# A change to a kernel

A Trainium2 kernel in raw Bass. Each change is traced through the code before it is run; then its result is given, and at the end why.

## The inputs

From the reference program:

~~~python
kernel_name = 'mk_conv_seq_d4_conv_nchw256_r4_854a8d'
~~~

The reference program's inputs, by name, type and shape:

~~~text
x: float32 [8, 64, 32, 32]
L0_conv_ln1_scale: float32 [64]
L0_conv_ln1_bias: float32 [64]
L0_conv_w_qkv: float32 [64, 192]
L0_conv_b_qkv: float32 [192]
L0_conv_w_proj: float32 [64, 64]
L0_conv_b_proj: float32 [64]
L0_conv_rel_bias_table: float32 [225, 8]
L0_conv_ln2_scale: float32 [64]
L0_conv_ln2_bias: float32 [64]
L0_conv_w_mlp1: float32 [64, 256]
L0_conv_b_mlp1: float32 [256]
L0_conv_w_mlp2: float32 [256, 64]
L0_conv_b_mlp2: float32 [64]
L1_conv_bias: float32 [64]
L1_conv_up_filter: float32 [12, 12]
L1_conv_down_filter: float32 [12, 12]
L2_conv_W_in: float32 [8, 32]
L2_conv_W_x: float32 [16, 33]
L2_conv_W_dt: float32 [1, 16]
L2_conv_b_dt: float32 [16]
L2_conv_A_logs: float32 [16, 16]
L2_conv_Ds: float32 [16]
L2_conv_W_out: float32 [16, 8]
L2_conv_gn_w: float32 [64]
L2_conv_gn_b: float32 [64]
L3_conv_ln_w: float32 [64]
L3_conv_ln_b: float32 [64]
L3_conv_skip_scale: float32 [1]
L3_conv_proj_w: float32 [64, 64]
L3_conv_proj_b: float32 [64]
L3_conv_in_w: float32 [64, 16]
L3_conv_conv_w: float32 [32, 1, 4]
L3_conv_conv_b: float32 [32]
L3_conv_xproj_w: float32 [36, 32]
L3_conv_dt_w: float32 [32, 4]
L3_conv_dt_b: float32 [32]
L3_conv_A_log: float32 [32, 16]
L3_conv_Dp: float32 [32]
L3_conv_out_w: float32 [16, 32]
L3_conv_fc1_w: float32 [256, 64]
L3_conv_fc1_b: float32 [256]
L3_conv_fc2_w: float32 [64, 256]
L3_conv_fc2_b: float32 [64]
~~~

## The kernel

This version passes the check below. Parts that the changes do not touch are left out, as marked.

~~~python
from contextlib import ExitStack
import numpy as np
import concourse.bass as bass
from concourse import mybir
F32 = mybir.dt.float32
F32R = mybir.dt.float32r
ALU = mybir.AluOpType
ACT = mybir.ActivationFunctionType
AX = mybir.AxisListType
ds = bass.ds
B, C, H, W = 8, 64, 32, 32
P = 128
# ... lines 13 to 15 left out
COLS = BL * HW
N = 512
CHUNKS = COLS // N
WS = 8
HEADS = 8
HD = C // HEADS
WIN = WS * WS
# ... lines 23 to 40 left out
TOK = 8
# ... lines 42 to 49 left out
def wait(eng, sem, value):
    if isinstance(value, int) and value <= 0:
        return
    eng.wait_ge(sem, value)
def live(p, n):
    return not isinstance(p, int) or 0 <= p < n
# ... lines 56 to 125 left out
    sel = np.zeros((P, 16, P), np.float32)
    seln = np.zeros((P, 8, P), np.float32)
    ysel = np.zeros((P, 4, 32), np.float32)
# ... lines 129 to 145 left out
    inw, xp, cw = i["L3_conv_in_w"], i["L3_conv_xproj_w"], i["L3_conv_conv_w"]
# ... lines 147 to 178 left out
class Scope:
    def __init__(self, nc, ctx):
        self.nc, self.ctx = nc, ctx
    def sb(self, name, shape, dt=F32):
        return self.ctx.enter_context(self.nc.sbuf_tensor(name, shape, dt))
    def banks(self, name, n, shape=(P, N), dt=F32):
        return [self.ctx.enter_context(self.nc.psum_tensor(f"{name}{k}", list(shape), dt)) for k in range(n)]
    def sem(self, name):
        return self.nc.alloc_semaphore(name=name)
def fetch(nc, ctx, dram, groups, tag=""):
# ... lines 189 to 192 left out
        def _(sp):
            for group in groups:
                at, width = layout(CONST[group])
                t, loaded = m.sb(f"k_{group}{tag}", [P, width]), m.sem(f"k_{group}{tag}_in")
                sp.dma_start(t[:], dram["pack_" + group]).then_inc(loaded, 16)
                found[group] = {name: t[:, lo:hi] for name, (lo, hi) in at.items()}, loaded
    return found
def layernorm(nc, consts, tag, src, dst, scale_name, bias_name, arrived=None):
    with ExitStack() as ctx:
        m = Scope(nc, ctx)
        c, const_in = consts["ln"]
# ... lines 204 to 208 left out
        block = ctx.enter_context(nc.Block())
        @block.tensor
        def _(pe):
            pe.wait_ge(const_in, 16)
            for n in range(CHUNKS + 2):
                if n < CHUNKS:
                    if arrived is not None:
                        pe.wait_ge(arrived[n * N // HW], 16 * HALVES)
                    wait(pe, norm_done, n - DEEP + 1)
                    pe.matmul(center[n % DEEP][:], c["center"], src[:, n * N:(n + 1) * N], start=True,
                              stop=True).then_inc(centered, 1)
                if n >= 2:
                    k = n - 2
                    pe.wait_ge(squared, k + 1)
                    wait(pe, logged, k - DEEP + 1)
                    pe.matmul(var[k % DEEP][:], c["mean"], square[:, k % DEEP], start=True,
                              stop=True).then_inc(var_done, 1)
        @block.scalar
        def _(act):
            act.preload_act_table_set("natural_log_exp_and_others")
            for n in range(CHUNKS + 2):
                if n < CHUNKS:
                    act.wait_ge(centered, n + 1)
                    wait(act, var_done, n - DEEP + 1)
                    act.activation(square[:, n % DEEP], center[n % DEEP][:], ACT.Square).then_inc(squared, 1)
                if n >= 2:
                    k = n - 2
                    act.wait_ge(var_done, k + 1)
                    act.activation(lnv[:, k % 2], var[k % DEEP][:], ACT.Ln, bias=LN_EPS).then_inc(logged, 1)
                    act.wait_ge(logged, k + 1)
                    wait(act, norm_done, k - DEEP + 1)
                    act.activation(rstd[:, k % DEEP], lnv[:, k % 2], ACT.Exp, scale=-0.5).then_inc(rstd_done, 1)
        @block.vector
        def _(dve):
            dve.wait_ge(const_in, 16)
            for n in range(CHUNKS):
                dve.wait_ge(rstd_done, n + 1)
                dve.wait_ge(squared, n + 1)
                dve.tensor_tensor(normed[:, n % 2], center[n % DEEP][:], rstd[:, n % DEEP],
                                  ALU.mult).then_inc(norm_done, 1)
                dve.wait_ge(norm_done, n + 1)
                dve.tensor_scalar(dst[:, n * N:(n + 1) * N], normed[:, n % 2], c[scale_name], c[bias_name],
                                  ALU.mult, ALU.add).then_inc(out_done, 1)
# ... lines 252 to 256 left out
def mlp(nc, consts, tag, group, src, resid, dst, out=None):
    with ExitStack() as ctx:
        m = Scope(nc, ctx)
        c, const_in = consts[group]
        hidden, act_out, total = m.banks(tag + "hid", 4), m.sb(tag + "gelu", [P, 2, 4, N]), m.banks(tag + "tot", 2)
        bias = m.sb(tag + "bias", [P, 1])
# ... lines 263 to 266 left out
        block = ctx.enter_context(nc.Block())
        @block.sync
        def _(sp):
            if out is not None:
                for n in range(CHUNKS):
                    sp.wait_ge(res_done, n + 1)
                    bl, at = n * N // HW, n * N % HW
                    for h in range(HALVES):
                        sp.dma_start(out[h * BL + bl, :, at:at + N],
                                     dst[h * C:(h + 1) * C, n * N:(n + 1) * N]).then_inc(stored, 16)
                sp.wait_ge(stored, 16 * HALVES * CHUNKS)
        @block.tensor
        def _(pe):
# ... lines 280 to 300 left out
        def _(act):
            act.wait_ge(const_in, 16)
            act.activation(w1[:, 0], c["w1"], ACT.Copy).then_inc(w1_hi, 1)
            def high(n):
                wait(act, hid_done, 4 * (n - 1))
                for h in range(HALVES):
                    split(act, src[:, n * N:(n + 1) * N], parts[:, n % 2, h], h, False).then_inc(hi_done, 1)
            high(0)
            for n in range(CHUNKS):
                if n + 1 < CHUNKS:
                    high(n + 1)
                wait(act, tot_done, n - 1)
                for unit in range(4):
                    k = unit % 2
                    act.wait_ge(hid_done, 4 * n + unit + 1)
                    act.activation(act_out[:, n % 2, unit], hidden[unit][:], ACT.Gelu,
                                   bias=c["b1"][:, k:k + 1]).then_inc(gelu_done, 1)
        @block.vector
        def _(dve):
# ... lines 320 to 338 left out
def attention(nc, consts, dram, xn, x):
    with ExitStack() as ctx:
        m = Scope(nc, ctx)
        c, const_in = consts["attn"]
        rel = m.sb("relrow", [P, WIN, HEADS])
        bias = m.sb("relbias", [P, HEADS, WIN])
# ... lines 345 to 356 left out
        rel_in, bias_done, zeroed = (m.sem("a_" + x) for x in ("rel", "bias", "zeroed"))
# ... lines 358 to 362 left out
        LAG_V, LAG_K, LAG_S, LAG_E, LAG_T, LAG_TO, LAG_O, LAG_N, LAG_Y = 3, 3, 4, 5, 6, 6, 7, 8, 9
        UN, PEEL = 8, 16
        block = ctx.enter_context(nc.Block())
# ... lines 366 to 368 left out
        def _(sp):
            for half in range(HALVES):
                for ny in range(WS):
                    at = half * WIN + ny * WS
                    src = dram["rel"][0:1, 0:1]
                    src = bass.AP(src.tensor, ny * REL * HEADS, [[HEADS, WS], [REL * HEADS, WS], [1, WS * HEADS]])
                    sp.dma_start(rel[at:at + WS].rearrange("p (a b) h -> p a (b h)", a=WS), src).then_inc(rel_in, 16)
        @block.scalar
        def _(act):
# ... lines 378 to 407 left out
        def _(pe):
# ... lines 409 to 479 left out
        def _(dve):
# ... lines 481 to 485 left out
            def body(s, u):
# ... lines 487 to 528 left out
                if (u - LAG_Y) % R == R - 1 and live(p, PAIRS):
                    dve.wait_ge(y_done, p + 1)
                    cols = ds((p + 1 - R) * WIN, ROWCOLS)
                    dve.scalar_tensor_tensor(out=x[:, cols], in0=ps_y[:, 0:ROWCOLS], scalar=c["bp"], in1=x[:, cols],
                                             op0=ALU.add, op1=ALU.add).then_inc(x_done, R)
            skewed(dve, PAIRS, UN, PEEL, body)
        @block.gpsimd
        def _(pool):
            pool.memset(qs[:], 0.0).then_inc(zeroed, 1)
            pool.wait_ge(const_in, 16)
            def body(s, u):
                p = s - LAG_K
                if live(p, PAIRS):
# ... lines 542 to 544 left out
                    pool.tensor_tensor(keys[:, b],
                                       ks[:, par, None, w * WIN:(w + 1) * WIN].to_broadcast([P, HEADS, WIN]),
                                       c["kmask"][:, :, None].to_broadcast([P, HEADS, WIN]),
                                       ALU.mult).then_inc(keys_done, 1)
                p = s - LAG_S
                if live(p, PAIRS):
                    b = (u - LAG_S) % 2
                    pool.wait_ge(top_done, p + 1)
# ... lines 553 to 562 stand in the diff
        lin, rect, act_y = (m.sb(t, [P, 2, N]) for t in ("lin", "rect", "acty"))
        act_parts = m.sb("actparts", [P, 3, 2, N], F32R)
        tile_out, tile_tok = m.sb("tileout", [P, 2, N]), m.sb("tiletok", [P, 2, N])
        ps_up, ps_down, ps_t = m.banks("psup", 3), m.banks("psdown", 3), m.banks("pstr", 2)
        band_hi, band_lo, tp_done, pos_hi, tp_out, act_hi = (
# ... lines 568 to 573 stand in the diff
        block = ctx.enter_context(nc.Block())
        @block.tensor
        def _(pe):
            pe.wait_ge(const_in, 16)
# ... lines 578 to 584 left out
            def product(bank, way, k, parts, first, last):
                for n, (of_band, of_data) in enumerate(((0, 0), (0, 1), (1, 0))):
                    mm = pe.matmul(bank[:], band_parts[:, way, of_band, k * P:(k + 1) * P], parts[:, of_data],
                                   start=(first and n == 0), stop=(last and n == 2))
# ... lines 589 to 603 left out
            def back(t):
# ... lines 605 to 628 left out
        def _(act):
# ... lines 630 to 666 left out
        def _(dve):
            def put(t):
                dve.wait_ge(back_done, t + 1)
                dve.tensor_copy(x.rearrange("p (b t n) -> p t b n", b=BL, n=P)[:, t],
                                ps_t[0][:].rearrange("p (b n) -> p b n", b=BL)).then_inc(x_done, 1)
            for t in range(TILES):
                dve.wait_ge(pos_hi, t + 1)
                dve.tensor_tensor(pos[:, t, 1], ps_t[t % 2][:], pos[:, t, 0].bitcast(F32),
                                  ALU.subtract).then_inc(tp_out, 1)
            def low(j):
                dve.wait_ge(act_hi, j + 1)
                wait(dve, acc_done, j - 2)
                dve.tensor_tensor(act_parts[:, j % 3, 1], act_y[:, j % 2], act_parts[:, j % 3, 0].bitcast(F32),
                                  ALU.subtract).then_inc(act_done, 1)
            for j in range(UPB):
                dve.wait_ge(lin_done, j + 1)
                dve.scalar_tensor_tensor(out=rect[:, j % 2], in0=lin[:, j % 2], scalar=SLOPE, in1=lin[:, j % 2],
                                         op0=ALU.mult, op1=ALU.max).then_inc(rect_done, 1)
                dve.wait_ge(rect_done, j + 1)
                wait(dve, act_done, j - 1)
                dve.tensor_scalar(act_y[:, j % 2], rect[:, j % 2], CLAMP, -CLAMP, ALU.min,
# ... lines 688 to 693 stand in the diff
            low(UPB - 1)
            for t in range((UPB - 1 - KM - LAG - 2) // BLK + 1, TILES):
                put(t)
        @block.gpsimd
        def _(pool):
            for way in range(2):
                pool.wait_ge(band_hi, way + 1)
                pool.tensor_tensor(band_parts[:, way, 1], bands[way], band_parts[:, way, 0].bitcast(F32),
# ... lines 702 to 719 stand in the diff
    def on_vector(dve):
        dve.tensor_scalar(low[:], c["alog"], AMAX, None, ALU.min).then_inc(low_done, 1)
        dve.wait_ge(grown_done, 1)
        dve.tensor_scalar(neg[:], grown[:], -1.0, None, ALU.mult).then_inc(neg_done, 1)
    def on_scalar(act):
        act.wait_ge(low_done, 1)
        act.activation(grown[:], low[:], ACT.Exp).then_inc(grown_done, 1)
        act.wait_ge(neg_done, 1)
    return neg, on_vector, on_scalar
UNITS = 128
UNROLL2, PEEL2 = 16, 16
def skewed2(eng, body):
    for s in range(PEEL2):
        body(s, s)
    with eng.Fori(0, (UNITS - PEEL2) // UNROLL2) as r:
        for u in range(UNROLL2):
            body(r * UNROLL2 + (PEEL2 + u), u)
    for s in range(UNITS, UNITS + PEEL2):
        body(s, s % UNROLL2)
def scan2(nc, consts, x, xt, y, selr, ysel):
    with ExitStack() as ctx:
        m = Scope(nc, ctx)
        c, const_in = consts["l2"]
        NPX, PX = 2 * N // TOK, N // TOK
        wdt, bdt2, wskip = m.sb("s_wdtb", [P, P]), m.sb("s_bdt2", [P, 1]), m.sb("s_wskip", [P, HALVES, P])
        xp = m.sb("s_xp", [P, N])
        delta, du = m.sb("s_delta", [P, N]), m.sb("s_du", [P, N])
        ex, one, ln = (m.sb("s_" + t, [P, N]) for t in ("ex", "one", "ln"))
        negid = m.sb("s_negid", [P, P], F32R)
        parts_b, parts_c, parts_d, parts_u = (m.sb("s_parts" + t, [P, 2, 2, N], F32R) for t in "bcdu")
        fore, aft = m.sb("s_fore", [P, 2, NPX, TOK]), m.sb("s_aft", [P, 2, NPX, TOK])
        ahead, back = (m.sb("s_" + t, [P, 4, 2 * N]) for t in ("ahead", "back"))
        prod = m.sb("s_prod", [P, 2, 2 * N])
        bs, cs = m.sb("s_bs", [P, 2, 2, N]), m.sb("s_cs", [P, 4, 2, N])
        ps_d, ps_u, feed = (m.banks("s_p" + t, 1, (P, 2 * N))[0] for t in ("d", "u", "feed"))
        ps_m, ps_y = (m.banks("s_p" + t, 1)[0] for t in "my")
        ready, zeroed = (m.sem("s_" + t) for t in ("ready", "zeroed"))
        xp_ps, xp_done, dt_ps, b_ps, c_ps, away_done, relu_done, ex_done, one_done, ln_done, grown_done, off_done, \
            log_done, delta_done, du_done, b_rest, c_rest = (m.sem("s_" + t) for t in (
                "xpps", "xpd", "dtps", "bps", "cps", "awayd", "relud", "exd", "oned", "lnd", "grownd", "offd",
                "logd", "deltad", "dud", "brest", "crest"))
        hi_d, hi_u, hi_b, hi_c, lo_d, lo_u, lo_b, lo_c = (
            m.sem("s_" + t) for t in ("hid", "hiu", "hib", "hic", "lod", "lou", "lob", "loc"))
        d_ps, fore_done, aft_done, u_rep, fed, ahead_done, back_done, prod_done, b_rep, b_copied, c_rep, \
# ... lines 764 to 769 stand in the diff
        block = ctx.enter_context(nc.Block())
        def place(u):
            u %= UNROLL2
# ... lines 773 to 779 stand in the diff
                        rows = slice(image // 4 * 64, image // 4 * 64 + 64)
                        mm = pe.matmul(bank, selr[rows, sel * P:(sel + 1) * P], parts[rows, part], start=(part == 0),
                                       stop=(part == 1), tile_position=(image // 4 * 64, 0))
                return mm
            def body(s, u):
                k, par, gi = u % 8, u // 8, s - u % 8
                p, v = s - LAG_D, u - LAG_D
                if live(p, UNITS):
                    half, j, g = place(v)
                    if v % 8 == 0:
                        pe.wait_ge(lo_u, p + 8)
                    wait(pe, fed, p)
                    spread((ps_u[:, 0:N], ps_u[:, N:2 * N]), (2 * j + g, 2 * j + 8 + g), (j, j + 4),
                           parts_u[:, half]).then_inc(u_rep, 1)
                if k in (3, 4) and live(s, UNITS):
# ... lines 795 to 797 left out
                if live(p, UNITS):
                    if v % 8 == 0:
                        pe.wait_ge(lo_d, p + 8)
                    wait(pe, fore_done, p)
                    wait(pe, aft_done, p)
                    spread((ps_d[:, 0:N], ps_d[:, N:2 * N]), (2 * j + g, 2 * j + 8 + g), (j, j + 4),
                           parts_d[:, half]).then_inc(d_ps, 1)
                q, w = s - LAG_B, u - LAG_B
                def states(i):
# ... lines 807 to 809 left out
                    if i == 1:
                        pe.wait_ge((b_copied, c_copied)[second], q - second + 1)
                    else:
                        if isinstance(q, int) and q == 0:
                            pe.wait_ge(lo_c, 8)
                        if 1 <= k <= 4 and live(s, UNITS):
                            pe.wait_ge((xp_done, relu_done, lo_b, lo_c)[k - 1], gi + 8)
                        if second:
                            pe.wait_ge(b_copied, q + 1)
                        else:
                            wait(pe, c_copied, q)
                    image = j + 4 * i
                    for part in range(2):
                        mm = pe.matmul(ps_m[:], selr[:, (16 + image) * P:(17 + image) * P],
                                       (parts_b, parts_c)[second][:, half, part], start=(part == 0), stop=(part == 1))
                    mm.then_inc((b_rep, c_rep)[second], 1)
                if live(q, UNITS):
                    states(0)
                o = s - LAG_Y
                if live(o, UNITS):
                    _, j, g = place(u - LAG_Y)
                    if (u - LAG_Y) % 8 == 0:
                        wait(pe, y_done, o)
                        off = 8 * o if isinstance(o, int) else o * 8
                        for h in range(HALVES):
# ... lines 835 to 841 stand in the diff
                            mm = pe.matmul(ps_y[quad * 32:(quad + 1) * 32].rearrange(
                                               "p (b h n) -> p h b n", h=HALVES, n=PX)[:, j % 2, j // 2::2],
                                           ysel[:, (2 * odd + g) * 32:(2 * odd + g + 1) * 32],
                                           terms[:, 2 * quad + odd], start=False, stop=(odd == 1 and g == 1),
                                           tile_position=(0, quad * 32), skip_group_check=True)
                    mm.then_inc(y_part, 1)
                if live(q, UNITS):
                    states(1)
                if k < 4 and live(s, UNITS):
                    if live(q, UNITS):
                        if w % 2:
                            pe.wait_ge(c_copied, q + 1)
                        else:
                            pe.wait_ge(b_copied, q + 2)
                    if k == 0:
# ... lines 857 to 862 stand in the diff
                        pe.wait_ge(relu_done, gi + 8)
                        pe.matmul(ps_m[:], c["wb"], xp[:], start=True, stop=True).then_inc(b_ps, 8)
                    if k == 3:
                        pe.wait_ge(lo_b, gi + 8)
                        pe.matmul(ps_m[:], c["wc"], xp[:], start=True, stop=True).then_inc(c_ps, 8)
            skewed2(pe, body)
        @block.scalar
# ... lines 870 to 878 stand in the diff
                    off = (o - 7) * 8
                    act.activation(y[:].rearrange("p h (b n) -> p b h n", n=HW)[:, :, :, ds(off, PX)],
                                   ps_y[:].rearrange("p (b h n) -> p b h n", h=HALVES, n=PX),
                                   ACT.Copy).then_inc(y_done, 8)
                p, v = s - LAG_D, u - LAG_D
                q, w = s - LAG_B, u - LAG_B
                rates = ps_d[:].rearrange("p (n t) -> p n t", t=TOK)
                def states(i):
                    second, buf = w % 2, w % (4 + 4 * (w % 2)) // 2
                    if live(q, UNITS):
                        act.wait_ge((b_rep, c_rep)[second], q - second + i + 1)
                        if second:
                            wait(act, prod_done, q - 7)
                        else:
                            wait(act, fed, q - 2)
                        act.activation((bs, cs)[second][:, buf, i], ps_m[:],
                                       ACT.Copy).then_inc((b_copied, c_copied)[second], 1)
                if k in (3, 4) and live(s, UNITS):
                    act.wait_ge((b_rest, c_rest)[k - 3], gi + 8)
                    act.activation((parts_b, parts_c)[k - 3][:, par, 1], ps_m[:],
                                   ACT.Copy).then_inc((lo_b, lo_c)[k - 3], 8)
                if live(p, UNITS):
                    b, g = v % 2, place(v)[2]
                    act.wait_ge(d_ps, p + 1)
                    wait(act, ahead_done, p - 1)
                    act.activation(fore[:, b, :, 1:], rates[:, :, 1:], ACT.Exp,
                                   scale=aneg[:, g:g + 1]).then_inc(fore_done, 1)
                states(0)
                if live(p, UNITS):
# ... lines 908 to 913 stand in the diff
                if k == 0:
                    act.wait_ge(xp_ps, gi + 8)
                    wait(act, c_ps, gi)
                    wait(act, du_done, gi)
                    act.activation(xp[:].rearrange("p (n t) -> p n t", t=TOK),
                                   ps_m[:].rearrange("p (t n) -> p n t", t=TOK), ACT.Copy).then_inc(xp_done, 8)
                if k == 1:
                    act.wait_ge(dt_ps, gi + 8)
                    wait(act, delta_done, gi)
                    act.activation(ex[:], ps_m[:], ACT.Abs, bias=bdt2[:, 0:1]).then_inc(away_done, 8)
                    wait(act, du_done, gi)
                    wait(act, hi_d, gi)
                    wait(act, lo_d, gi)
# ... lines 927 to 954 stand in the diff
            dve.wait_ge(const_in, 16)
            dve.tensor_scalar(wdt[:], c["wdt"], c["wx0"], None, ALU.mult).then_inc(ready, 1)
            dve.tensor_scalar(bdt2[:], c["bdt"], 2.0, None, ALU.mult).then_inc(ready, 1)
            for h in range(HALVES):
                dve.scalar_tensor_tensor(out=wskip[:, h], in0=c["wxp"][:, h * P:(h + 1) * P], scalar=2.0,
                                         in1=c["dskrow"], op0=ALU.mult, op1=ALU.mult).then_inc(ready, 1)
            dve.tensor_copy(negid[:], c["negid"]).then_inc(ready, 1)
            a_on_vector(dve)
            dve.wait_ge(zeroed, 2)
            def body(s, u):
                p, v = s - LAG_A, u - LAG_A
                if live(p, UNITS):
                    b, buf = v % 2, v % 4 // 2
                    dve.wait_ge(u_rep, p + 1)
                    if v % 2 == 0:
                        dve.wait_ge(b_copied, p + 2)
                    wait(dve, back_done, p)
                    dve.tensor_tensor(feed[:], ps_u[:], bs[:, buf].rearrange("p i n -> p (i n)"),
                                      ALU.mult).then_inc(fed, 1)
                if live(p, UNITS):
                    f, a = fore[:, b].rearrange("p n t -> p (n t)"), aft[:, b].rearrange("p n t -> p (n t)")
                    dve.wait_ge(fed, p + 1)
                    dve.wait_ge(fore_done, p + 1)
                    wait(dve, prod_done, p - 3)
                    dve.tensor_tensor_scan(ahead[:, v % 4], f, feed[:], 0.0, ALU.mult, ALU.add).then_inc(ahead_done, 1)
                    dve.wait_ge(aft_done, p + 1)
# ... lines 981 to 999 stand in the diff
                    wait(pool, y_part, p - 1)
# ... lines 1001 to 1009 stand in the diff
                    pool.wait_ge(ln_done, gi + 8)
                    pool.tensor_tensor(ex[:], ln[:], ex[:], ALU.add).then_inc(log_done, 8)
# ... lines 1012 to 1029 stand in the diff
                                       ALU.subtract).then_inc(lo_u, 8)
            skewed2(pool, body)
def gated(nc, consts, tag, group, src, y, func, dst, sums=None):
    with ExitStack() as ctx:
        m = Scope(nc, ctx)
        c, const_in = consts[group]
        gate, gated_y = m.sb(tag + "gate", [P, 2, N]), m.sb(tag + "gy", [P, 2, HALVES, N])
        ps_z, ps_o = m.banks(tag + "psz", 3), m.banks(tag + "pso", 2)
        z_done, gate_done, gy_done, o_done, dst_done = (
            m.sem(tag + t) for t in ("zd", "gated", "gyd", "od", "dstd"))
        block = ctx.enter_context(nc.Block())
        units = [(n, h) for n in range(CHUNKS) for h in range(HALVES)]
        @block.tensor
        def _(pe):
            pe.wait_ge(const_in, 16)
            for k in range(len(units) + 2):
                if k < len(units):
                    n, h = units[k]
                    wait(pe, gate_done, k - 2)
                    pe.matmul(ps_z[k % 3][:], c["wz"][:, h * P:(h + 1) * P], src[:, n * N:(n + 1) * N], start=True,
                              stop=True).then_inc(z_done, 1)
                if k >= 2 and k % 2 == 1:
                    n = k // 2 - 1
                    pe.wait_ge(gy_done, k - 1)
                    wait(pe, dst_done, n - 1)
                    for h in range(HALVES):
                        mm = pe.matmul(ps_o[n % 2][h * C:(h + 1) * C], c["wo"], gated_y[:, n % 2, h], start=True,
                                       stop=True, tile_position=(0, h * C))
                    mm.then_inc(o_done, 1)
        @block.scalar
        def _(act):
            for k in range(len(units)):
                act.wait_ge(z_done, k + 1)
                wait(act, gy_done, k - 1)
                act.activation(gate[:, k % 2], ps_z[k % 3][:], func).then_inc(gate_done, 1)
        @block.vector
        def _(dve):
# ... lines 1067 to 1084 left out
def groupnorm(nc, consts, src, sums, x):
    with ExitStack() as ctx:
        m = Scope(nc, ctx)
        c, const_in = consts["l2post"]
# ... lines 1089 to 1096 left out
        block = ctx.enter_context(nc.Block())
        @block.tensor
        def _(pe):
            pe.wait_ge(const_in, 16)
            pe.wait_ge(total_done, 1)
            pe.matmul(ps_m[:], c["gavg"], total[:], start=True, stop=True).then_inc(mean_ps, 1)
            pe.wait_ge(square_done, BL)
            pe.matmul(ps_v[:], c["gavg"], square[:], start=True, stop=True).then_inc(var_ps, 1)
        @block.scalar
        def _(act):
            act.preload_act_table_set("natural_log_exp_and_others")
            act.wait_ge(mean_done, 1)
            for bl in range(BL):
                wait(act, square_done, bl)
                act.activation(spread[:], src[:, bl * HW:(bl + 1) * HW], ACT.Square, bias=means[:, bl:bl + 1],
                               accum_out=square[:, bl:bl + 1]).then_inc(square_done, 1)
            act.wait_ge(var_ps, 1)
            act.activation(lnv[:], ps_v[:], ACT.Ln, scale=1.0 / HW, bias=LN_EPS).then_inc(logged, 1)
            act.wait_ge(logged, 1)
            act.activation(rstd[:], lnv[:], ACT.Exp, scale=-0.5).then_inc(rstd_done, 1)
            act.wait_ge(gain_done, 1)
            act.wait_ge(offset_done, 1)
            for bl in range(BL):
                wait(act, x_done, bl - 1)
                act.activation(scaled[:, bl % 2], src[:, bl * HW:(bl + 1) * HW], ACT.Identity,
                               scale=gain[:, bl:bl + 1], bias=offset[:, bl:bl + 1]).then_inc(scaled_done, 1)
        @block.vector
        def _(dve):
# ... lines 1125 to 1140 left out
def convolve3(nc, consts, xn, xc):
    with ExitStack() as ctx:
        m = Scope(nc, ctx)
        c, const_in = consts["l3conv"]
# ... lines 1145 to 1148 left out
        folded_done, w_hi, w_lo, zeroed, hi_done, lo_done, conv_done, silu_done = (
            m.sem("c_" + t) for t in ("foldedd", "whi", "wlo", "zeroed", "hi", "lo", "convd", "silud"))
        block = ctx.enter_context(nc.Block())
# ... lines 1152 to 1155 left out
        def _(pe):
            pe.wait_ge(w_lo, 1)
            pe.wait_ge(zeroed, 1)
            for u, (n, h) in enumerate(units):
                bl, at = place(n)
                wait(pe, silu_done, u - 3)
                pe.wait_ge(lo_done, u + 1)
                for back in range(taps):
                    for part in range(2):
                        mm = pe.matmul(banks[u % 4][:], w[:, part, taps - 1 - back],
                                       parts[:, h, bl, at - back:at - back + N], start=(back == 0 and part == 0),
                                       stop=(back == taps - 1 and part == 1))
                mm.then_inc(conv_done, 1)
        @block.scalar
        def _(act):
            def high(n):
                bl, at = place(n)
                for h in range(HALVES):
                    split(act, xn[:, n * N:(n + 1) * N], parts[:, h, bl, at:at + N], h, False).then_inc(hi_done, 1)
            act.wait_ge(folded_done, taps)
            act.activation(w[:, 0], folded[:], ACT.Copy).then_inc(w_hi, 1)
            high(0)
            for u, (n, h) in enumerate(units):
                if h == 0 and n + 1 < CHUNKS:
                    high(n + 1)
                act.wait_ge(conv_done, u + 1)
                act.activation(xc[:, h, n * N:(n + 1) * N], banks[u % 4][:], ACT.Silu,
                               bias=c["convb"]).then_inc(silu_done, 1)
        @block.vector
        def _(dve):
            dve.wait_ge(const_in, 16)
            for k in range(taps):
                dve.tensor_tensor(folded[:, k], c["wxi"], c["convw"][:, k * P:(k + 1) * P],
                                  ALU.mult).then_inc(folded_done, 1)
            dve.memset(parts[:, :, :, 0:taps].bitcast(F32), 0.0).then_inc(zeroed, 1)
            dve.wait_ge(w_hi, 1)
            dve.tensor_tensor(w[:, 1], folded[:], w[:, 0].bitcast(F32), ALU.subtract).then_inc(w_lo, 1)
            for u, (n, h) in enumerate(units):
                bl, at = place(n)
                dve.wait_ge(hi_done, u + 1)
                split(dve, xn[:, n * N:(n + 1) * N], parts[:, h, bl, at:at + N], h, True).then_inc(lo_done, 1)
def project3(nc, consts, src, x, out, resid):
    with ExitStack() as ctx:
        m = Scope(nc, ctx)
        c, const_in = consts["l3post"]
        banks = m.banks("j_ps", 3)
        proj_done, out_done, resid_done = (m.sem("j_" + t) for t in ("projd", "outd", "residd"))
        block = ctx.enter_context(nc.Block())
        @block.tensor
        def _(pe):
            pe.wait_ge(const_in, 16)
            for n in range(CHUNKS):
                wait(pe, out_done, n - 2)
                pe.matmul(banks[n % 3][:], c["wpj"], src[:, n * N:(n + 1) * N], start=True,
                          stop=True).then_inc(proj_done, 1)
        @block.vector
        def _(dve):
            dve.wait_ge(const_in, 16)
            for n in range(CHUNKS):
                cols = slice(n * N, (n + 1) * N)
                dve.wait_ge(proj_done, n + 1)
                dve.scalar_tensor_tensor(out=out[:, cols], in0=banks[n % 3][:], scalar=c["pjb"], in1=x[:, cols],
                                         op0=ALU.add, op1=ALU.add).then_inc(out_done, 1)
        @block.gpsimd
        def _(pool):
            for n in range(CHUNKS):
                cols = slice(n * N, (n + 1) * N)
                pool.wait_ge(out_done, n + 1)
                pool.tensor_tensor(resid[:, cols], out[:, cols], x[:, cols], ALU.add).then_inc(resid_done, 1)
def scan3(nc, consts, xc, selr, ysel):
    with ExitStack() as ctx:
        m = Scope(nc, ctx)
        c, const_in = consts["l3"]
        wdt = m.sb("r_wdtb", [P, P])
        delta, du, grown = m.sb("r_delta", [P, N]), m.sb("r_du", [P, N]), m.sb("r_grown", [P, N])
        relu, ex, one, ln, bcf = (m.sb("r_" + t, [P, N]) for t in ("relu", "ex", "one", "ln", "bcf"))
        parts = m.sb("r_parts", [P, 2, 3, 2, N], F32R)
        decay = m.sb("r_decay", [P, 2, Q4, N])
        state, prod = m.sb("r_state", [P, 2, Q4, N]), m.sb("r_prod", [P, 2, Q4, N])
        carry = m.sb("r_carry", [P, Q4, Q4])
        bs, cs = m.sb("r_bs", [P, 2, Q4, N]), m.sb("r_cs", [P, 2, Q4, N])
# ... lines 1237 to 1239 left out
        dt_ps, bc_ps, away_done, relu_done, ex_done, one_done, ln_done, grown_done, off_done, log_done, delta_done, \
            du_done, bcf_done = (m.sem("r_" + t) for t in (
                "dtps", "bcps", "awayd", "relud", "exd", "oned", "lnd", "grownd", "offd", "logd", "deltad", "dud",
                "bcfd"))
        hi_d, hi_u, hi_bc, lo_d, lo_u, lo_bc = (m.sem("r_" + t) for t in ("hid", "hiu", "hibc", "lod", "lou", "lobc"))
        d_ps, decayed, u_rep, fed, scanned, multiplied, b_rep, c_rep, b_copied, c_copied, carried, y_part, y_done = (
# ... lines 1246 to 1248 left out
        LAG_B, LAG_D, LAG_U, LAG_Y = 2, 5, 6, 7
        DT, DU, BC = range(3)
        block = ctx.enter_context(nc.Block())
# ... lines 1252 to 1256 left out
        def _(pe):
# ... lines 1258 to 1327 left out
        def _(act):
# ... lines 1329 to 1393 left out
        def _(dve):
            dve.wait_ge(const_in, 16)
            a_on_vector(dve)
            def body(s, u):
                p, v = s - LAG_U, u - LAG_U
                if live(p, STEPS):
# ... lines 1400 to 1406 left out
                    def scan(q):
# ... lines 1408 to 1436 left out
        def _(pool):
# ... lines 1438 to 1481 left out
def load(nc, m, dram, x):
    arrived = [m.sem(f"x_in{bl}") for bl in range(BL)]
    with nc.Block() as block:
        @block.sync
        def _(sp):
            for bl in range(BL):
                for h in range(HALVES):
                    sp.dma_start(x[h * C:(h + 1) * C, bl * HW:(bl + 1) * HW],
                                 dram["x"][h * BL + bl]).then_inc(arrived[bl], 16)
    return arrived
def program(nc, dram, out):
    with ExitStack() as kept:
        m = Scope(nc, kept)
        x, y = m.sb("x_act", [P, COLS]), m.sb("y_inner", [P, HALVES, COLS])
        selr, ysel = m.sb("selr", [P, 24 * P], F32R), m.sb("ysel", [P, 4 * 32])
        arrived = load(nc, m, dram, x)
        with ExitStack() as scan_consts:
            consts = fetch(nc, scan_consts, dram, ["l2"])
            xt = Scope(nc, scan_consts).sb("x_tokens", [P, COLS])
            with ExitStack() as first_consts:
                consts |= fetch(nc, first_consts, dram, ["ln", "attn", "mlp0", "scan", "fir"])
                with nc.cleanup_on_exit(), ExitStack() as layer:
                    xn = Scope(nc, layer).sb("x_norm0", [P, COLS])
                    layernorm(nc, consts, "n1", x, xn, "ln1_scale", "ln1_bias", arrived)
                    attention(nc, consts, dram, xn, x)
# ... lines 1507 to 1514 stand in the diff
        with ExitStack() as scan_consts:
            consts = fetch(nc, scan_consts, dram, ["l3"])
            with ExitStack() as first_consts:
                consts |= fetch(nc, first_consts, dram, ["l2post", "ln", "l3conv"], "3")
                with nc.cleanup_on_exit(), ExitStack() as layer:
                    mem = Scope(nc, layer)
# ... lines 1521 to 1525 left out
            scan3(nc, consts, y[:].rearrange("p h n -> p (h n)"), selr, ysel)
        mixed = m.sb("mixed3", [P, COLS])
        consts = fetch(nc, kept, dram, ["l3post", "ln", "mlp3"], "4")
# ... lines 1529 to 1551 left out
~~~

## The check

Each version is built for the chip and then run in the instruction-level simulator with its race detector on. The run must end, and the outputs must be finite and agree with the reference within bounds. A version can fail by a data race, a semaphore race, a deadlock, NaN or inf, wrong values, a read of memory that it has not written, or a refusal by the build. The simulator fills memory that was never written with NaN and refuses most reads of bytes that still belong to an earlier tile.

## Change 1, to the kernel above

~~~diff
--- before.py
+++ after.py
@@ -553,10 +553,11 @@
                     pool.tensor_tensor(logit[:, b], logit[:, b], top[:, b, :, None].to_broadcast([P, HEADS, WIN]),
                                        ALU.subtract).then_inc(shifted, 1)
             skewed(pool, PAIRS, UN, PEEL, body)
-def antialiased(nc, consts, x, xt):
+def antialiased(nc, consts, x, xt, selr, ysel):
     with ExitStack() as ctx:
         m = Scope(nc, ctx)
         c, const_in = consts["fir"]
+        scan, scan_in = consts["scan"]
         bands = c["up"], c["down"]
         band_parts = m.sb("bandparts", [P, 2, 2, KM * P], F32R)
         pos = m.sb("pos", [P, TILES, 2, N], F32R)
@@ -568,6 +569,7 @@
             m.sem("f_" + t) for t in ("bandhi", "bandlo", "tp", "poshi", "tpout", "acthi"))
         up_done, lin_done, rect_done, clamped, act_done, acc_done, tile_done, back_done, x_done, tok_done, xt_done, split_done = (
             m.sem("f_" + t) for t in ("up", "lin", "rect", "clamped", "act", "acc", "tile", "back", "x", "tok", "xt", "split"))
+        copied = m.sem("f_copied")
         LAG = 3
         def sources(j):
             return [(t, j - BLK * t) for t in range(TILES) if 0 <= j - BLK * t < KM]
@@ -688,6 +690,15 @@
                                   ALU.max).then_inc(clamped, 1)
                 if j >= 1:
                     low(j - 1)
+                if j == 8:
+                    dve.wait_ge(scan_in, 16)
+                    dve.tensor_copy(selr[:, 0:8 * P], scan["sel"][:, 0:8 * P]).then_inc(copied, 1)
+                if j == 10:
+                    dve.tensor_copy(selr[:, 8 * P:16 * P], scan["sel"][:, 8 * P:16 * P]).then_inc(copied, 1)
+                if j == 12:
+                    dve.tensor_copy(selr[:, 16 * P:], scan["seln"]).then_inc(copied, 1)
+                if j == 14:
+                    dve.tensor_copy(ysel[:], scan["ysel"]).then_inc(copied, 1)
                 t, rest = divmod(j - KM - LAG - 2, BLK)
                 if rest == 0 and t >= 0:
                     put(t)
@@ -702,18 +713,6 @@
                                    ALU.subtract).then_inc(band_lo, 1)
 STEPS = 64
 UNROLL, PEEL = 8, 8
-def selectors(nc, consts, selr, ysel):
-    with ExitStack() as ctx:
-        m = Scope(nc, ctx)
-        c, const_in = consts["scan"]
-        copied = m.sem("z_copied")
-        block = ctx.enter_context(nc.Block())
-        @block.vector
-        def _(dve):
-            dve.wait_ge(const_in, 16)
-            dve.tensor_copy(selr[:, 0:16 * P], c["sel"]).then_inc(copied, 1)
-            dve.tensor_copy(selr[:, 16 * P:], c["seln"]).then_inc(copied, 1)
-            dve.tensor_copy(ysel[:], c["ysel"]).then_inc(copied, 1)
 def prepare_a(m, tag, c, blocks_of_a):
     low, grown, neg = (m.sb(tag + t, [P, blocks_of_a]) for t in ("alow", "agrown", "aneg"))
     low_done, grown_done, neg_done = (m.sem(tag + t) for t in ("alowd", "agrownd", "anegd"))
@@ -764,6 +763,7 @@
             c_copied, y_part, y_done = (m.sem("s_" + t) for t in (
                 "dps", "fored", "aftd", "urep", "fed", "aheadd", "backd", "prodd", "brepd", "bcop",
                 "crepd", "ccop", "ypart", "ydone"))
+        last_done = m.sem("s_lastd")
         summed = [m.sem("s_summed" + t) for t in "01"]
         aneg, a_on_vector, a_on_scalar = prepare_a(m, "s_", c, 2)
         LAG_B, LAG_D, LAG_A, LAG_S, LAG_P, LAG_Y, LAG_E = 7, 8, 9, 10, 12, 13, 14
@@ -773,7 +773,7 @@
             return u // 8, (0, 2, 1, 3)[u % 8 // 2], u % 2
         @block.tensor
         def _(pe):
-            pe.wait_ge(ready, 5)
+            pe.wait_ge(const_in, 16)
             def spread(banks, sels, images, parts):
                 for part in range(2):
                     for bank, sel, image in zip(banks, sels, images):
@@ -835,7 +835,10 @@
                             px = x[:].rearrange("p (b n) -> p b n", n=HW)[:, :, ds(off, PX)]
                             pe.matmul(ps_y[:].rearrange("p (b h n) -> p h b n", h=HALVES, n=PX)[:, h], wskip[:, h], px,
                                       start=(h == 0), stop=False, skip_group_check=True)
-                    pe.wait_ge(prod_done, o + 1)
+                    if isinstance(o, int) and o == UNITS - 1:
+                        pe.wait_ge(last_done, 1)
+                    else:
+                        pe.wait_ge(prod_done, o + 1)
                     terms = prod[:, (u - LAG_Y) % 2].rearrange("p (n t) -> p t n", t=TOK)
                     for odd in range(2):
                         for quad in range(4):
@@ -857,6 +860,8 @@
                         pe.matmul(ps_m[:], c["wxp"][:, par * P:(par + 1) * P], xt[:, ds((s - u) * 32, N)],
                                   start=True, stop=True).then_inc(xp_ps, 8)
                     if k == 1:
+                        if isinstance(s, int) and s == 1:
+                            pe.wait_ge(ready, 5)
                         pe.wait_ge(xp_done, gi + 8)
                         pe.matmul(ps_m[:], wdt[:], xp[:], start=True, stop=True).then_inc(dt_ps, 8)
                     if k == 2:
@@ -870,9 +875,21 @@
         def _(act):
             act.preload_act_table_set("natural_log_exp_and_others")
             a_on_scalar(act)
-            act.wait_ge(zeroed, 2)
             def body(s, u):
                 k, par, gi = u % 8, u // 8, s - u % 8
+                first = isinstance(s, int) and s < 8
+                def increment():
+                    act.wait_ge(ex_done, gi + 8)
+                    act.activation(one[:], ex[:], ACT.Copy, bias=1.0).then_inc(one_done, 8)
+                def logarithm():
+                    act.wait_ge(one_done, gi + 8)
+                    act.activation(ln[:], one[:], ACT.Ln).then_inc(ln_done, 8)
+                    act.wait_ge(ln_done, gi + 8)
+                    act.activation(one[:], one[:], ACT.Copy, bias=-1.0).then_inc(grown_done, 8)
+                def high_u():
+                    act.wait_ge(du_done, gi + 8)
+                    wait(act, u_rep, gi - 8)
+                    act.activation(parts_u[:, par, 0], du[:], ACT.Copy).then_inc(hi_u, 8)
                 o = s - LAG_E
                 if (u - LAG_E) % 8 == 7 and live(o, UNITS):
                     act.wait_ge(y_part, o + 1)
@@ -908,6 +925,8 @@
                     wait(act, back_done, p - 1)
                     act.activation(aft[:, b, :, :TOK - 1], rates[:, :, :TOK - 1], ACT.Exp,
                                    scale=aneg[:, g:g + 1]).then_inc(aft_done, 1)
+                if isinstance(s, int) and s == 7:
+                    high_u()
                 states(1)
                 if not live(s, UNITS):
                     return
@@ -927,28 +946,27 @@
                     act.activation(delta[:], ps_m[:], ACT.Relu, bias=bdt2[:, 0:1]).then_inc(relu_done, 8)
                     act.wait_ge(away_done, gi + 8)
                     act.activation(ex[:], ex[:], ACT.Exp, scale=-1.0).then_inc(ex_done, 8)
+                if k == 1 and first:
+                    increment()
+                    logarithm()
                 if k == 2:
                     act.wait_ge(b_ps, gi + 8)
                     wait(act, b_rep, gi - 8)
                     act.activation(parts_b[:, par, 0], ps_m[:], ACT.Copy).then_inc(hi_b, 8)
-                    act.wait_ge(ex_done, gi + 8)
-                    act.activation(one[:], ex[:], ACT.Copy, bias=1.0).then_inc(one_done, 8)
+                    if not first:
+                        increment()
                 if k == 3:
                     act.wait_ge(c_ps, gi + 8)
                     wait(act, c_rep, gi - 8)
                     act.activation(parts_c[:, par, 0], ps_m[:], ACT.Copy).then_inc(hi_c, 8)
-                    act.wait_ge(one_done, gi + 8)
-                    act.activation(ln[:], one[:], ACT.Ln).then_inc(ln_done, 8)
-                    act.wait_ge(ln_done, gi + 8)
-                    act.activation(one[:], one[:], ACT.Copy, bias=-1.0).then_inc(grown_done, 8)
+                    if not first:
+                        logarithm()
                 if k == 5:
                     act.wait_ge(delta_done, gi + 8)
                     wait(act, d_ps, gi - 8)
                     act.activation(parts_d[:, par, 0], delta[:], ACT.Copy).then_inc(hi_d, 8)
-                if k == 6:
-                    act.wait_ge(du_done, gi + 8)
-                    wait(act, u_rep, gi - 8)
-                    act.activation(parts_u[:, par, 0], du[:], ACT.Copy).then_inc(hi_u, 8)
+                if k == 6 and not first:
+                    high_u()
             skewed2(act, body)
         @block.vector
         def _(dve):
@@ -981,19 +999,52 @@
                     wait(dve, summed[b], 8 * (p - b) - 16)
                     dve.tensor_tensor_scan(back[:, v % 4, ::-1], a[:, ::-1], feed[:, ::-1], 0.0, ALU.mult,
                                            ALU.add).then_inc(back_done, 1)
+                if isinstance(p, int) and p == UNITS - 1:
+                    dve.wait_ge(ahead_done, UNITS)
+                    dve.wait_ge(back_done, UNITS)
+                    dve.tensor_tensor(ahead[:, v % 4], ahead[:, v % 4], back[:, v % 4], ALU.add).then_inc(summed[1], 16)
+                    dve.wait_ge(summed[1], 8 * UNITS)
+                    dve.wait_ge(c_copied, UNITS)
+                    dve.wait_ge(y_part, UNITS - 2)
+                    dve.tensor_tensor(prod[:, 1], ahead[:, v % 4], cs[:, v % 8 // 2].rearrange("p i n -> p (i n)"),
+                                      ALU.mult).then_inc(last_done, 1)
+                if not (isinstance(s, int) and s < 8):
+                    return
+                if s == 4:
+                    dve.wait_ge(grown_done, 8)
+                    dve.tensor_tensor(ex[:], ex[:], one[:], ALU.subtract).then_inc(off_done, 8)
+                    dve.wait_ge(off_done, 8)
+                    dve.wait_ge(ln_done, 8)
+                    dve.tensor_tensor(ex[:], ln[:], ex[:], ALU.add).then_inc(log_done, 8)
+                    dve.wait_ge(log_done, 8)
+                    dve.wait_ge(relu_done, 8)
+                    dve.tensor_tensor(delta[:], delta[:], ex[:], ALU.add).then_inc(delta_done, 8)
+                if s == 5:
+                    dve.wait_ge(delta_done, 8)
+                    dve.wait_ge(xp_done, 8)
+                    dve.tensor_tensor(du[:], delta[:], xp[:], ALU.mult).then_inc(du_done, 8)
+                if s == 6:
+                    dve.wait_ge(hi_d, 8)
+                    dve.tensor_tensor(parts_d[:, 0, 1], delta[:], parts_d[:, 0, 0].bitcast(F32),
+                                      ALU.subtract).then_inc(lo_d, 8)
+                if s == 7:
+                    dve.wait_ge(hi_u, 8)
+                    dve.tensor_tensor(parts_u[:, 0, 1], du[:], parts_u[:, 0, 0].bitcast(F32),
+                                      ALU.subtract).then_inc(lo_u, 8)
             skewed2(dve, body)
         @block.gpsimd
         def _(pool):
-            for t in (fore, aft):
-                pool.memset(t[:], 0.0).then_inc(zeroed, 1)
+            pool.memset(fore[:, :, :, 0:1], 0.0).then_inc(zeroed, 1)
+            pool.memset(aft[:, :, :, TOK - 1:TOK], 0.0).then_inc(zeroed, 1)
             def body(s, u):
                 k, par, gi = u % 8, u // 8, s - u % 8
+                first = isinstance(s, int) and s < 8
                 p, v = s - LAG_P, u - LAG_P
                 f, z = s - LAG_S, u - LAG_S
-                if live(f, UNITS):
+                if live(f, UNITS - 1):
                     pool.wait_ge(ahead_done, f + 1)
                     pool.wait_ge(back_done, f + 1)
-                if live(p, UNITS):
+                if live(p, UNITS - 1):
                     b, buf = v % 2, v % 8 // 2
                     if v % 2 == 0:
                         pool.wait_ge(c_copied, p + 2)
@@ -1001,9 +1052,9 @@
                     pool.wait_ge(summed[b], 8 * (p - b) + 16)
                     pool.tensor_tensor(prod[:, b], ahead[:, v % 4], cs[:, buf].rearrange("p i n -> p (i n)"),
                                        ALU.mult).then_inc(prod_done, 1)
-                if live(f, UNITS):
+                if live(f, UNITS - 1):
                     pool.dma_start(ahead[:, z % 4], back[:, z % 4], accum_op=ALU.add).then_inc(summed[z % 2], 16)
-                if k == 4 and live(s, UNITS):
+                if k == 4 and live(s, UNITS) and not first:
                     pool.wait_ge(grown_done, gi + 8)
                     pool.tensor_tensor(ex[:], ex[:], one[:], ALU.subtract).then_inc(off_done, 8)
                     pool.wait_ge(off_done, gi + 8)
@@ -1012,18 +1063,18 @@
                     pool.wait_ge(log_done, gi + 8)
                     pool.wait_ge(relu_done, gi + 8)
                     pool.tensor_tensor(delta[:], delta[:], ex[:], ALU.add).then_inc(delta_done, 8)
-                if k == 5 and live(s, UNITS):
+                if k == 5 and live(s, UNITS) and not first:
                     pool.wait_ge(delta_done, gi + 8)
                     pool.wait_ge(xp_done, gi + 8)
                     wait(pool, hi_u, gi)
                     wait(pool, lo_u, gi)
                     pool.tensor_tensor(du[:], delta[:], xp[:], ALU.mult).then_inc(du_done, 8)
-                if k == 6 and live(s, UNITS):
+                if k == 6 and live(s, UNITS) and not first:
                     pool.wait_ge(hi_d, gi + 8)
                     wait(pool, d_ps, gi - 8)
                     pool.tensor_tensor(parts_d[:, par, 1], delta[:], parts_d[:, par, 0].bitcast(F32),
                                        ALU.subtract).then_inc(lo_d, 8)
-                if k == 7 and live(s, UNITS):
+                if k == 7 and live(s, UNITS) and not first:
                     pool.wait_ge(hi_u, gi + 8)
                     wait(pool, u_rep, gi - 8)
                     pool.tensor_tensor(parts_u[:, par, 1], du[:], parts_u[:, par, 0].bitcast(F32),
@@ -1507,8 +1558,7 @@
                     layernorm(nc, consts, "n2", x, xn, "ln2_scale", "ln2_bias")
                     mlp(nc, consts, "m0", "mlp0", xn, x, x)
                 with nc.cleanup_on_exit():
-                    antialiased(nc, consts, x, xt)
-                    selectors(nc, consts, selr, ysel)
+                    antialiased(nc, consts, x, xt, selr, ysel)
             with nc.cleanup_on_exit():
                 scan2(nc, consts, x, xt, y, selr, ysel)
         xn = m.sb("x_norm3", [P, COLS])
~~~

### Trace

1. The hunks, in order.
 - `antialiased` takes `selr, ysel` and binds `scan, scan_in`.
 - New semaphore `copied`.
 - Four DVE copies at j = 8, 10, 12, 14 fill `selr` and `ysel`, and `selectors` is removed.
 - New semaphore `last_done`.
 - PE start waits `const_in` instead of `ready` 5, which moves to s = 1.
 - PE unit 127 waits `last_done`.
 - ACT loses `zeroed`, and for s < 8 moves `one`, `ln` and `parts_u`.
 - DVE gains the first group's delta, du and low parts, plus the sum and product of unit 127.
 - Pool memsets shrink to one column, and Pool skips the first group and unit 127.
 - The call site changes.

2. Are all selector bytes written before use? The slices 0:8P, 8P:16P and 16P: cover all 24P columns of `selr`, and `ysel[:]` is whole. The first copy follows `scan_in` 16, and the later ones follow it on the same queue. The source pack is fetched within `first_consts`, which encloses the call. UPB is on a left-out line. `pos` has TILES of 512 columns for COLS = 4096, so TILES is 8, and `sources` steps by BLK per tile. The printed lines give no sign of a trip count below 15. Nothing in `antialiased` reads these buffers, and `scan2` starts after the block ends.

3. Does PE read prepared weights too early? At s = 0 it reads `c["wxp"]`, covered by `const_in` 16, and `xt`, which `antialiased` wrote before its block ended. `wdt` is first read at s = 1, after `wait_ge(ready, 5)`. `negid` (s = 3) and `wskip` (unit 0 at s = 13) come later. ACT reads `bdt2` only after `dt_ps` 8, which follows `ready`. This closes.

4. Does dropping `zeroed` on ACT leave an overlap? Pool writes `fore[..., 0:1]` and `aft[..., 7:8]`. ACT writes `fore[..., 1:]` and `aft[..., :7]`. These are disjoint, and DVE waits `zeroed` 2 before its scans. The bytes that are no longer cleared are written by ACT before `fore_done` and `aft_done`.

5. First group by hand.
 - ACT at s = 1 gives `away_done`, `relu_done`, `ex_done`, `one_done`, `ln_done` and `grown_done` = 8.
 - DVE at s = 4 waits 8 on grown, ln and relu, and raises `off_done`, `log_done` and `delta_done` to 8.
 - DVE at s = 5 raises `du_done` to 8.
 - ACT at s = 5 waits `delta_done` 8 and gives `hi_d` 8. DVE at s = 6 gives `lo_d` 8.
 - ACT at s = 7 runs `states(0)`, whose `b_rep` 1 needs ACT's `lo_c` 8 from s = 4, then `high_u` on `du_done` 8. DVE at s = 7 gives `lo_u` 8.
 - PE at s = 8 waits `lo_u` 8 and `lo_d` 8.
 No cycle appears.

6. These semaphores now have two writers, DVE then Pool. Can Pool's second increment overtake DVE's first?
 - `delta_done`, `off_done`, `log_done`: Pool at s = 12 waits `grown_done` 16. ACT raises that after waiting `delta_done` 8 at s = 9.
 - `du_done`: Pool at s = 13 waits `xp_done` 16, raised after ACT waits `du_done` 8 at s = 8.
 - `lo_d`: `hi_d` 16 follows ACT's `lo_d` 8 wait at s = 9.
 - `lo_u`: Pool waits 8 itself at s = 13.
 Every handover is ordered. Overwrites of `ex`, `one`, `ln`, `delta` and `du` follow from the same waits.

7. A middle trip, s = 12 with p = 3 on DVE: `isinstance` is false for loop values from s = 16, and s = 12 is not below 8. The new DVE blocks are therefore skipped and Pool does this work as before.

8. Last unit, indices. DVE reaches p = 127 at s = 136, u = 8, v = -1, so v % 4 = 3, v % 8 // 2 = 3 and b = 1. PE at s = 140 has u = 12, and (12 - 13) % 2 = 1, matching `prod[:, 1]`. `y_part` ≥ 126 means that unit 125, the last user of that slot, was read. `c_copied` 128 covers `cs` slot 3. Data placement is right.

9. Last unit, counts on `summed[1]`. The odd DMAs 1, 3, ..., 125 are 63 transfers, 63 * 16 = 1008. DVE's `.then_inc(summed[1], 16)` makes 1024 = 8 * UNITS. DVE's own wait for 1024 needs every contribution, so it is exact.

10. Pool also waits on it. For p = 125: `pool.wait_ge(summed[b], 8 * (p - b) + 16)` = 8 * 124 + 16 = 1008, meant to say that DMA 125 has landed. Is DVE's +16 ordered after DMA 125? Before its add, DVE has these waits: `prod_done` p - 3 = 124; `summed[1]` ≥ 8 * 126 - 16 = 992, which covers DMA 123 only; `ahead_done` 128 and `back_done` 128, its own; and `fed`, `fore_done`, `aft_done`, `u_rep`.

11. Does any of those carry DMA 125 indirectly? Pool at s = 135 multiplies unit 123 first, raising `prod_done` to 124, and only afterwards issues `pool.dma_start(ahead[:, z % 4], ...)` for f = 125. `prod_done` 124 therefore precedes even the issue. ACT's exponentials wait `ahead_done` 126 and `back_done` 126, from DVE. ACT's C copies wait `prod_done` q - 7, at most 120. PE before `u_rep` 128 has waited at most `prod_done` 122, at o = 121. None waits on DMA 125. The waits for `c_copied` and `y_part` 126 stand after the increment.

12. Consequence: with the semaphore at 992, DVE's +16 alone can make 1008, or mix with part of DMA 125's sixteen increments. Pool at s = 137 could then read `ahead[:, 1]` while the accumulate is still in flight. The Trainium skill's DMA page says that the engines' completions count separately and that only the full count means landed, with one semaphore per in-flight slot. A foreign +16 in the same count breaks that. The two scans and the add on DVE take time, so values may well come out right on a normal schedule, but no wait enforces it.

13. Other ends: Pool's `live(f, UNITS - 1)` stops at 126. Unit 126 waits `summed[0]` ≥ 8 * 126 + 16 = 1024 from 64 even DMAs, all Pool's. PE's waits for `prod_done` 126 and 127 are met by Pool, and `last_done` by DVE. There is no deadlock. The in-place add into `ahead` slot 3 follows product 123.

14. Weighing: selector copies, first-group handovers and tail indices hold. The one unordered place is `summed[1]`, where DVE's increment and DMA 125's can both meet Pool's wait for 1008. The possible data race on `ahead` slot 1 is only its effect. The forecast is a semaphore race near the end of `scan2`; a pass remains possible if the detector judges only the order that occurred.

Verdict before the run: it fails with a semaphore race (chance of passing: 17 in 100).

### Result

The version failed with a semaphore race.

~~~text
SemaphoreRace: DVE (I-5985) increments semaphore 153:s_summed1 from 1008 to 1024 and is not ordered after Pool (I-6329)'s wait for it >= 1008, which can be met by Pool (I-6319) (incremented it to 1008) and also by this update: on hardware the wait may pass after either.
~~~

## Trying a fix

Steps 10 to 12 found this: DVE (I-5985) is the in-place add of unit 127, Pool (I-6319) is DMA 125, and Pool (I-6329) is product 125's wait for 1008. The sum needs its own count, so `last_done` takes it, and PE waits for 2.

~~~diff
--- before.py
+++ after.py
@@ -837,5 +837,5 @@
                                       start=(h == 0), stop=False, skip_group_check=True)
                     if isinstance(o, int) and o == UNITS - 1:
-                        pe.wait_ge(last_done, 1)
+                        pe.wait_ge(last_done, 2)
                     else:
                         pe.wait_ge(prod_done, o + 1)
@@ -1003,6 +1003,6 @@
                     dve.wait_ge(ahead_done, UNITS)
                     dve.wait_ge(back_done, UNITS)
-                    dve.tensor_tensor(ahead[:, v % 4], ahead[:, v % 4], back[:, v % 4], ALU.add).then_inc(summed[1], 16)
-                    dve.wait_ge(summed[1], 8 * UNITS)
+                    dve.tensor_tensor(ahead[:, v % 4], ahead[:, v % 4], back[:, v % 4], ALU.add).then_inc(last_done, 1)
+                    dve.wait_ge(last_done, 1)
                     dve.wait_ge(c_copied, UNITS)
                     dve.wait_ge(y_part, UNITS - 2)
~~~

`summed[1]` now counts only the 63 odd DMAs and ends at 1008, so Pool's last odd wait means DMA 125 landed. No printed wait needs 1024 from it. On `last_done`, DVE raises 1, waits for it, then the product raises 2, which PE awaits before reading `prod[:, 1]`. The add touches slot 3, apart from DMA 125's slot 1. A second hidden race in the tail or the first group's handovers is the remaining risk; it seems small. Chance of passing: 90 in 100.

The patched version passed the check.

The pass confirms that the race on `summed[1]` is gone and that no other fault showed; the patched version was not run on a chip. The patch cures the fault: `summed[1]` is left to the DMAs, and `last_done` orders sum, product and PE's read. It gives up no part of the change. The dropped wait for 1024 also took in DMA 125, which the product of unit 127 does not need.

## Why change 1 failed

For a `>=` wait, an increment that it did not count makes no semaphore race with it when it is ordered after the wait, or after the increments that the wait counted. The message shows the rule applied: DVE's update is ordered after neither. Before the change, Pool issued DMA 127 behind its own wait for unit 125, so the next 16 on `summed[1]` came after that wait.

A chip could be harmed (not run): Pool could read `ahead` slot 1 before `back` is fully added.

The trace in hindsight. The forecast of the trace was right. Steps 9 to 11 decided it, and they hold. Step 2 rests on unprinted lines for UPB, and step 3 for the place of the `negid` read; the patched version keeps both, so they caused no failure there. The result settles step 14's doubt whether the detector judges only the order that occurred: it reported DVE's update from 1008 to 1024, although the DMA had already made 1008. The handovers of step 6 and the tail indices of step 8 stand unchanged in the patched version. The early read of `ahead` slot 1, named as an effect, was not reported; the patched version removes its cause.

To carry over. When an increment of a semaphore moves to another engine or queue, as here from a DMA to DVE, recompute every wait on that semaphore. To avoid a semaphore race, for each `>=` wait that does not count the moved increment, check that the increment is ordered after the wait, or after the increments which that wait counts.
